# A change to a kernel

A Trainium2 kernel in Tile for eight cores. Each change is traced through the code before it is run; then its result is given, and at the end why.

## The inputs

From the reference program:

~~~python
kernel_name = 'mk_flamingo_gated_d1_seqx_r4_3bbf6c'
~~~

The reference program's inputs, by name, type and shape, before any split over the cores:

~~~text
x: bfloat16 [16, 256, 256]
ctx_1024: bfloat16 [16, 256, 256]
g_xattn: bfloat16 [1]
g_ffn: bfloat16 [1]
L0_xattn_Wq: bfloat16 [256, 256]
L0_xattn_bq: bfloat16 [256]
L0_xattn_Wk: bfloat16 [256, 256]
L0_xattn_bk: bfloat16 [256]
L0_xattn_Wv: bfloat16 [256, 256]
L0_xattn_bv: bfloat16 [256]
L0_xattn_Wo: bfloat16 [256, 256]
L0_xattn_bo: bfloat16 [256]
L0_ffn_w_router: bfloat16 [256, 8]
L0_ffn_w1: bfloat16 [8, 256, 512]
L0_ffn_w3: bfloat16 [8, 256, 512]
L0_ffn_w2: bfloat16 [8, 512, 256]
L0_ffn_ws1: bfloat16 [256, 512]
L0_ffn_ws3: bfloat16 [256, 512]
L0_ffn_ws2: bfloat16 [512, 256]
~~~

## The kernel

This version passes the check below.

~~~python
from concourse import mybir
import concourse.bass as bass
dt = mybir.dt
AF = mybir.ActivationFunctionType
ALU = mybir.AluOpType
AX = mybir.AxisListType
BF, F32 = dt.bfloat16, dt.float32
CAP = 96.0
UNSAFE_SQ = (4.0 * 60.0) ** 2
def input_shard_spec():
    ax = ("core_a", "core_b", "hbm")
    return {"x": (ax, None, None), "ctx_1024": (ax, None, None)}
def kernel(tc, ins, outs):
    nc = tc.nc
    x, ctx, out = ins["x"], ins["ctx_1024"], outs[0]
    w = {k[3:]: v for k, v in ins.items() if k.startswith("L0_")}
    with (
        tc.sbuf_pool(name="cst", bufs=1) as C,
        tc.sbuf_pool(name="wk", bufs=3) as W,
        tc.psum_pool(name="ps2", bufs=2) as P2,
        tc.psum_pool(name="ps3", bufs=3) as P3,
        tc.psum_pool(name="ps1", bufs=1) as P1,
    ):
        ones = C.tile([128, 128], BF, name="ones")
        nc.vector.memset(ones[:], 1.0)
        zrow = C.tile([128, 512], BF, name="zrow")
        nc.vector.memset(zrow[:], 0.0)
        ident = C.tile([128, 128], BF, name="ident")
        nc.gpsimd.affine_select(out=ident[:], in_=ones[:], compare_op=ALU.is_equal, fill=0.0, base=0,
                                pattern=[[-1, 128]], channel_multiplier=1)
        mhalf = C.tile([128, 2], F32, name="mhalf")
        nc.vector.memset(mhalf[:], -0.5)
        wn = {nm: C.tile([128, 2, 256], BF, name=nm + "_n") for nm in ("Wk", "Wq", "Wv", "Wo")}
        x_sb = C.tile([128, 2, 2, 256], BF, name="x_sb")
        c_sb = C.tile([128, 2, 2, 256], BF, name="c_sb")
        def ldw(eng, nm):
            eng.dma_start(out=wn[nm][:], in_=w["xattn_" + nm][:, :].rearrange("(t p) d -> p t d", p=128))
        def ldc(eng, b):
            eng.dma_start(out=c_sb[:, b], in_=ctx[b].rearrange("(t p) d -> p t d", p=128))
        def ldx(eng, g):
            eng.dma_start(out=x_sb[:, g], in_=x[:, g * 128:(g + 1) * 128, :].rearrange("b p d -> p b d"))
        bqr = C.tile([1, 256], BF, name="bqr")
        bvb = C.tile([128, 256], BF, name="bvb")
        bob = C.tile([128, 256], BF, name="bob")
        gx = C.tile([128, 2], BF, name="gx")
        wr = C.tile([128, 2, 8], BF, name="wr")
        ldx(nc.sync, 0)
        ldc(nc.scalar, 0)
        ldw(nc.sync, "Wk")
        ldw(nc.scalar, "Wq")
        warm = C.tile([128, 2], F32, name="warm")
        nc.scalar.activation(warm[:], mhalf[:], AF.Exp)
        nc.sync.dma_start(out=bqr[:], in_=w["xattn_bq"][None, :])
        ldw(nc.sync, "Wv")
        nc.sync.dma_start(out=bvb[:], in_=w["xattn_bv"][None, :].to_broadcast([128, 256]))
        ldc(nc.sync, 1)
        ldx(nc.sync, 1)
        nc.sync.dma_start(out=gx[:, 0:1], in_=ins["g_xattn"][None, :].to_broadcast([128, 1]))
        nc.sync.dma_start(out=gx[:, 1:2], in_=ins["g_ffn"][None, :].to_broadcast([128, 1]))
        ldw(nc.sync, "Wo")
        nc.sync.dma_start(out=bob[:], in_=w["xattn_bo"][None, :].to_broadcast([128, 256]))
        nc.sync.dma_start(out=wr[:], in_=w["ffn_w_router"][:, :].rearrange("(k p) e -> p k e", p=128))
        ws1 = C.tile([128, 2, 512], BF, name="ws1")
        ws3 = C.tile([128, 2, 512], BF, name="ws3")
        ws2 = C.tile([128, 4, 256], BF, name="ws2")
        nc.sync.dma_start(out=ws1[:], in_=w["ffn_ws1"][:, :].rearrange("(k p) h -> p k h", p=128))
        nc.sync.dma_start(out=ws3[:], in_=w["ffn_ws3"][:, :].rearrange("(k p) h -> p k h", p=128))
        nc.sync.dma_start(out=ws2[:], in_=w["ffn_ws2"][:, :].rearrange("(k p) d -> p k d", p=128))
        w1 = C.tile([128, 8, 2, 512], BF, name="w1")
        w3 = C.tile([128, 8, 2, 512], BF, name="w3")
        w2 = C.tile([128, 8, 4, 256], BF, name="w2")
        for e in range(8):
            nc.sync.dma_start(out=w1[:, e], in_=w["ffn_w1"][e].rearrange("(k p) h -> p k h", p=128))
            nc.sync.dma_start(out=w3[:, e], in_=w["ffn_w3"][e].rearrange("(k p) h -> p k h", p=128))
            nc.sync.dma_start(out=w2[:, e], in_=w["ffn_w2"][e].rearrange("(k p) d -> p k d", p=128))
        pm = P1.tile([128, 512], F32, name="pm", tag="o")
        def warm_pe(n, cols=512):
            for _ in range(n):
                nc.tensor.matmul(pm[:, 0:cols], ones[:], zrow[:, 0:cols], start=True, stop=True)
        warm_pe(6)
        V = C.tile([128, 2, 2, 16, 17], BF, name="V")
        nc.gpsimd.memset(V[:, :, :, :, 16:17], 1.0)
        hb = C.tile([128, 8], BF, name="hb")
        with nc.allow_low_precision("sums of zeros and a single one"):
            nc.vector.tensor_reduce(hb[:], ident[:].rearrange("p (j d) -> p j d", d=16), axis=AX.X, op=ALU.add)
        mcol = C.tile([128, 2], F32, name="mcol")
        nc.vector.tensor_reduce(mcol[:], hb[:].rearrange("p (i r) -> p r i", r=2), axis=AX.X, op=ALU.add)
        ltri = C.tile([128, 128], BF, name="ltri")
        nc.gpsimd.affine_select(out=ltri[:], in_=ones[:], compare_op=ALU.is_gt, fill=0.0, base=0,
                                pattern=[[1, 128]], channel_multiplier=-1)
        iota1 = C.tile([128, 128], BF, name="iota1")
        nc.gpsimd.iota(iota1[:], pattern=[[1, 128]], base=1, channel_multiplier=0, allow_small_or_imprecise_dtypes=True)
        bcol = C.tile([128, 2], F32, name="bcol")
        tg = C.tile([128, 2], F32, name="tg")
        def tr(dst, src):
            nc.tensor.transpose(dst, src, ident[:])
        def copy(eng, dst, src):
            if eng == "a":
                nc.scalar.copy(dst, src)
            else:
                nc.vector.tensor_copy(dst, src)
        def wT(nm, eng, scale=None, P=P3, tag="m"):
            t = C.tile([128, 2, 256], BF, name=nm + "_T")
            pt = P.tile([128, 2, 2, 128], BF, name="pt", tag=tag)
            for k in range(2):
                for r in range(2):
                    tr(pt[:, k, r, :], wn[nm][:, r, k * 128:(k + 1) * 128])
            if scale is not None:
                nc.vector.tensor_scalar(t[:], pt[:].rearrange("p k r f -> p k (r f)"), scale, None, ALU.mult)
            else:
                copy(eng, t[:], pt[:].rearrange("p k r f -> p k (r f)"))
            return t
        def transT(srcs, dst, eng):
            pt = P3.tile([128, 2, 2, 128], BF, name="pt", tag="m")
            for i, s in enumerate(srcs):
                for k in range(2):
                    tr(pt[:, k, i, :], s[:, k * 128:(k + 1) * 128])
            copy(eng, dst, pt[:].rearrange("p k r f -> p k (r f)"))
        def layernorm(src, dst, eng=None):
            n = src.shape[1]
            st = W.tile([128, n, 6], F32, name="st", tag="st")
            mv = W.tile([128, n, 2], F32, name="mv", tag="mv")
            for i in range(n):
                nc.vector.bn_stats(st[:, i, :], src[:, i, :])
                nc.vector.bn_aggr(mv[:, i, :], st[:, i, :])
            ve = W.tile([128, n], F32, name="ve", tag="ve")
            nc.vector.tensor_scalar(ve[:], mv[:, :, 1], 1e-5, None, ALU.add)
            rs = W.tile([128, n], F32, name="rs", tag="rs")
            nc.gpsimd.tensor_tensor(rs[:], ve[:], mhalf[:, 0:n], ALU.pow)
            for i in range(n):
                (eng or nc.vector).tensor_scalar(dst[:, i, :], src[:, i, :], mv[:, i, 0:1], rs[:, i:i + 1], ALU.subtract, ALU.mult)
        kT = C.tile([128, 2, 2, 256], BF, name="kT")
        qr = C.tile([128, 2, 2, 256], BF, name="qr")
        qT = C.tile([128, 2, 2, 2, 2, 128], BF, name="qT")
        xn = C.tile([128, 2, 2, 256], BF, name="xn")
        cT = C.tile([128, 2, 2, 256], BF, name="cT")
        xnT = C.tile([128, 2, 2, 256], BF, name="xnT")
        def kproj(b, h, eng):
            pp = P3.tile([128, 256], F32, name="pp", tag="m")
            for k in range(2):
                nc.tensor.matmul(pp[:], wkT[:, k, h * 128:(h + 1) * 128], cT[:, b, k, :], start=k == 0, stop=k == 1)
            copy(eng, kT[:, b, h], pp[:])
        def vproj(b):
            pp = P3.tile([128, 2, 256], F32, name="pp", tag="m")
            for t in range(2):
                for k in range(2):
                    nc.tensor.matmul(pp[:, t, :], cT[:, b, k, t * 128:(t + 1) * 128], wvT[:, k, :], start=k == 0, stop=k == 1)
            for t in range(2):
                nc.vector.tensor_tensor(V[:, b, t, :, 0:16], pp[:, t].rearrange("p (h d) -> p h d", d=16),
                                        bvb[:].rearrange("p (h d) -> p h d", d=16), ALU.add)
        def xtrans(g, bs, eng):
            n = len(bs)
            pt = P3.tile([128, 2, n * 128], BF, name="pt", tag="m")
            for i, b in enumerate(bs):
                for k in range(2):
                    tr(pt[:, k, i * 128:(i + 1) * 128], xn[:, g, b, k * 128:(k + 1) * 128])
            copy(eng, xnT[:, g, :, bs[0] * 128:(bs[0] + n) * 128], pt[:])
        def qproj(g, bs, h, eng):
            n = len(bs) * 128
            cols = slice(bs[0] * 128, bs[0] * 128 + n)
            pp = P3.tile([128, n], F32, name="pp", tag="m")
            for k in range(2):
                nc.tensor.matmul(pp[:], wqT[:, k, h * 128:(h + 1) * 128], xnT[:, g, k, cols], start=k == 0, stop=k == 1)
            if eng == "a":
                nc.scalar.activation(qr[:, g, h, cols], pp[:], AF.Identity, bias=bcol[:, h:h + 1])
            else:
                nc.vector.tensor_scalar(qr[:, g, h, cols], pp[:], bcol[:, h:h + 1], None, ALU.add)
            for par in range(2):
                nc.vector.tensor_scalar(qT[:, g, par, h].rearrange("p b t -> p (b t)")[:, cols], qr[:, g, h, cols],
                                        mcol[:, par:par + 1], None, ALU.mult)
        x2 = C.tile([128, 2, 2, 256], F32, name="x2")
        xb = C.tile([128, 2, 2, 256], F32, name="xb")
        xn2 = C.tile([128, 2, 2, 256], BF, name="xn2")
        xn2T = C.tile([128, 2, 2, 256], BF, name="xn2T")
        pos, pTs = {}, {}
        def S(j):
            g, b, h, ip = j // 8, (j // 4) % 2, (j // 2) % 2, 2 * (j % 2)
            ps = P2.tile([128, 2, 2, 2, 128], F32, name="ps", tag="s")
            for kc in range(2):
                for i in range(2):
                    r = 32 * (ip + i)
                    nc.tensor.matmul(ps[:, i, kc], kT[r:r + 32, b, h, kc * 128:(kc + 1) * 128],
                                     qT[r:r + 32, g, :, h, b, :], start=True, stop=True)
            pT = W.tile([128, 2, 2, 2, 128], BF, name="pT", tag="pT", bufs=4)
            nc.scalar.activation(pT[:], ps[:], AF.Exp, scale=0.25)
            pTs[j] = pT
        def PV(j):
            b, h, ip = (j // 4) % 2, (j // 2) % 2, 2 * (j % 2)
            if j % 4 == 0:
                pos[j // 4] = P1.tile([128, 16, 17], F32, name="po", tag="o")
            po, pT = pos[j // 4], pTs[j]
            for i in range(2):
                for par in range(2):
                    hd = h * 8 + 2 * (ip + i) + par
                    for kc in range(2):
                        nc.tensor.matmul(po[:, hd, :], pT[:, i, kc, par, :], V[:, b, kc, hd, :], start=kc == 0, stop=kc == 1)
        ons, oTs = {}, {}
        def norm(u):
            po = pos[u]
            rec = W.tile([128, 16], F32, name="rec", tag="rec")
            nc.vector.reciprocal(rec[:], po[:, :, 16])
            on = W.tile([128, 256], BF, name="on", tag="on")
            nc.vector.tensor_tensor(on[:].rearrange("p (h d) -> p h d", d=16), po[:, :, 0:16],
                                    rec[:].unsqueeze(2).to_broadcast([128, 16, 16]), ALU.mult)
            ons[u] = on
        def post1a(u):
            g, b = u // 2, u % 2
            on = ons[u]
            pt = P3.tile([128, 256], BF, name="pt", tag="m")
            for k in range(2):
                tr(pt[:, k * 128:(k + 1) * 128], on[:, k * 128:(k + 1) * 128])
            oT = W.tile([128, 256], BF, name="oT", tag="oT")
            nc.vector.tensor_copy(oT[:], pt[:])
            oTs[u] = oT
        def post1b(u):
            g, b = u // 2, u % 2
            oT = oTs[u]
            pw = P3.tile([128, 256], F32, name="pw", tag="m")
            for k in range(2):
                nc.tensor.matmul(pw[:], oT[:, k * 128:(k + 1) * 128], woT[:, k, :], start=k == 0, stop=k == 1)
            nc.vector.tensor_tensor(x2[:, g, b, :], pw[:], xb[:, g, b, :], ALU.add)
            layernorm(x2[:, g, b:b + 1, :], xn2[:, g, b:b + 1, :])
        lgs = [C.tile([128, 2, 8], F32, name=f"lg{g}") for g in range(2)]
        def post2(u):
            g, b = u // 2, u % 2
            pt2 = P3.tile([128, 2, 128], BF, name="pt2", tag="m")
            for k in range(2):
                tr(pt2[:, k, :], xn2[:, g, b, k * 128:(k + 1) * 128])
            nc.vector.tensor_copy(xn2T[:, g, :, b * 128:(b + 1) * 128], pt2[:])
            pl = P3.tile([128, 8], F32, name="pl", tag="m")
            for k in range(2):
                nc.tensor.matmul(pl[:], xn2T[:, g, k, b * 128:(b + 1) * 128], wr[:, k, :], start=k == 0, stop=k == 1)
            nc.vector.tensor_copy(lgs[g][:, b, :], pl[:])
        M = C.tile([128, 2, 2, 8], BF, name="M")
        cwb = C.tile([128, 2, 2, 8], BF, name="cwb")
        rks = [C.tile([128, 2, 8], F32, name=f"rk{g}") for g in range(2)]
        cw2 = C.tile([128, 2, 2, 8], F32, name="cw2")
        csort = C.tile([128, 2, 8], F32, name="csort")
        ctop = C.tile([128, 2, 8], F32, name="ctop")
        code = C.tile([1, 2], dt.int32, name="code")
        codes = [None, None]
        frac8 = C.tile([128, 8], F32, name="frac8")
        nc.gpsimd.iota(frac8[:], pattern=[[1, 8]], base=0, channel_multiplier=0, allow_small_or_imprecise_dtypes=True)
        unsafe = C.tile([1, 1], F32, name="unsafe")
        def bounds():
            sqk = C.tile([128, 2, 2, 256], BF, name="sqk")
            sqq = C.tile([128, 2, 2, 256], BF, name="sqq")
            for b in range(2):
                nc.gpsimd.tensor_tensor(sqk[:, b], kT[:, b], kT[:, b], ALU.mult)
            for g in range(2):
                nc.gpsimd.tensor_tensor(sqq[:, g], qr[:, g], qr[:, g], ALU.mult)
            pb = P3.tile([128, 2, 8, 8], F32, name="pb", tag="m")
            for i, sq in enumerate((sqk, sqq)):
                for j in range(8):
                    nc.tensor.matmul(pb[:, i, j, :], sq[:, j // 4, (j // 2) % 2, (j % 2) * 128:(j % 2 + 1) * 128], hb[:], start=True, stop=True)
            mk = W.tile([128, 2], BF, name="mk", tag="mk")
            nc.vector.tensor_reduce(mk[:], pb[:].rearrange("p i j h -> p i (j h)"), axis=AX.X, op=ALU.max)
            pk = P3.tile([1, 2, 128], F32, name="pk", tag="m")
            for i in range(2):
                nc.tensor.matmul(pk[:, i, :], mk[:, i:i + 1], ident[:], start=True, stop=True)
            kk = W.tile([1, 2], F32, name="kk", tag="kk")
            nc.vector.tensor_reduce(kk[:], pk[:], axis=AX.X, op=ALU.max)
            nc.vector.tensor_scalar(unsafe[:], kk[:, 0:1], kk[:, 1:2], UNSAFE_SQ, ALU.mult, ALU.is_gt)
            nc.vector.tensor_scalar(unsafe[:], unsafe[:], 4.0, None, ALU.mult)
        def flags(g):
            pn = P3.tile([128, 8], F32, name="pn", tag="m")
            for b in range(2):
                nc.tensor.matmul(pn[:], ones[:], M[:, g, b, :], start=b == 0, stop=b == 1)
            nc.vector.scalar_tensor_tensor(csort[:, g], frac8[:], 1.0 / 16.0, pn[:], ALU.mult, ALU.add)
            cf = W.tile([1, 9], F32, name="cf", tag="cf")
            nc.vector.tensor_scalar(cf[:, 0:8], csort[0:1, g], CAP + 0.75, None, ALU.is_gt)
            nc.vector.tensor_copy(cf[:, 8:9], unsafe[:])
            cs = W.tile([1, 1], F32, name="cs", tag="cs")
            nc.vector.tensor_reduce(cs[:], cf[:], axis=AX.X, op=ALU.add)
            nc.vector.tensor_copy(code[:, g:g + 1], cs[:])
            codes[g] = nc.values_load(code[0:1, g:g + 1], min_val=0, max_val=12)
        def overflow(g, i):
            nc.vector.max(ctop[:, g], csort[:, g])
            sel = W.tile([128, 8], F32, name="sel", tag="sel")
            nc.vector.tensor_scalar(sel[:], csort[:, g], ctop[:, g, i:i + 1], None, ALU.is_equal)
            tmp = W.tile([128, 2, 8], F32, name="tmp", tag="tmp")
            ei = W.tile([128, 1], F32, name="ei", tag="ei")
            nc.vector.tensor_tensor(tmp[:, 0], sel[:], frac8[:], ALU.mult)
            nc.vector.tensor_reduce(ei[:], tmp[:, 0], axis=AX.X, op=ALU.add)
            eint = W.tile([1, 1], dt.int32, name="eint", tag="eint")
            nc.vector.tensor_copy(eint[:], ei[0:1, :])
            e = nc.tensor.value_load(eint[0:1, 0:1], min_val=0, max_val=7)
            rki = W.tile([128, 2], F32, name="rki", tag="rki")
            cwi = W.tile([128, 2], BF, name="cwi", tag="cwi")
            for src, dst in ((rks[g][:], rki), (cwb[:, g], cwi)):
                nc.vector.tensor_tensor(tmp[:], src, sel[:].unsqueeze(1).to_broadcast([128, 2, 8]), ALU.mult)
                with nc.allow_low_precision("one nonzero term"):
                    nc.vector.tensor_reduce(dst[:], tmp[:], axis=AX.X, op=ALU.add)
            G = W.tile([128, 2, 128], BF, name="Go", tag="Go", bufs=1)
            for t in range(2):
                nc.vector.tensor_scalar(G[:, t], iota1[:], CAP, rki[:, t:t + 1], ALU.add, ALU.is_equal)
            px = P3.tile([128, 2, 128], F32, name="pxo", tag="m")
            for k in range(2):
                for t in range(2):
                    nc.tensor.matmul(px[:, k], xn2[:, g, t, k * 128:(k + 1) * 128], G[:, t], start=t == 0, stop=t == 1)
            xo = W.tile([128, 2, 128], BF, name="xo", tag="xo", bufs=1)
            nc.vector.tensor_copy(xo[:], px[:])
            pc = P3.tile([128, 1], F32, name="pco", tag="m")
            for t in range(2):
                nc.tensor.matmul(pc[:], G[:, t], cwi[:, t:t + 1], start=t == 0, stop=t == 1)
            cs = W.tile([128, 1], F32, name="cso", tag="cso")
            nc.vector.tensor_scalar(cs[:], pc[:], tg3[:, 2:3], None, ALU.mult)
            pg = P3.tile([128, 2, 128], BF, name="pgo", tag="m")
            for t in range(2):
                tr(pg[:, t], G[:, t])
            gt = W.tile([128, 2, 128], BF, name="gto", tag="gto", bufs=1)
            nc.vector.tensor_copy(gt[:], pg[:])
            p = P2.tile([128, 2, 4, 128], F32, name="p", tag="s")
            for wi, wt in enumerate((w1, w3)):
                wf = wt[:].rearrange("p e k h -> p (e k h)")
                for c in range(4):
                    for k in range(2):
                        nc.tensor.matmul(p[:, wi, c], wf[:, bass.ds(e * 1024 + (k * 512 + c * 128), 128)], xo[:, k],
                                         start=k == 0, stop=k == 1)
            h = W.tile([128, 4, 128], BF, name="h", tag="h")
            act_mul(h[:], p[:, 0], p[:, 1], [128, 4, 128], False, None)
            py = P3.tile([128, 256], F32, name="py", tag="m")
            wf = w2[:].rearrange("p e c d -> p (e c d)")
            for c in range(4):
                nc.tensor.matmul(py[:], h[:, c], wf[:, bass.ds(e * 1024 + c * 256, 256)], start=c == 0, stop=c == 3)
            ys = W.tile([128, 256], BF, name="ys", tag="ys")
            nc.vector.tensor_scalar(ys[:], py[:], cs[:], None, ALU.mult)
            for t in range(2):
                nc.tensor.matmul(accs[g][:, t, :], gt[:, t], ys[:], start=False, stop=True, skip_group_check=True)
        def redo(g):
            for b in range(2):
                po = P3.tile([128, 16, 17], F32, name="po", tag="m")
                for hd in range(16):
                    h, i, par = hd // 8, (hd % 8) // 2, hd % 2
                    ps = P2.tile([128, 256], F32, name="psq", tag="s")
                    nc.tensor.matmul(ps[:], qT[32 * i:32 * i + 32, g, par, h, b, :], kT[32 * i:32 * i + 32, b, h, :], start=True, stop=True)
                    mx = W.tile([128, 1], F32, name="mx", tag="mx")
                    nc.vector.tensor_reduce(mx[:], ps[:], axis=AX.X, op=ALU.max)
                    nc.vector.tensor_scalar(mx[:], mx[:], -0.25, None, ALU.mult)
                    pe = W.tile([128, 256], BF, name="pe", tag="on")
                    nc.scalar.activation(pe[:], ps[:], AF.Exp, bias=mx[:], scale=0.25)
                    pt = P3.tile([128, 2, 128], BF, name="pt", tag="m")
                    for k in range(2):
                        tr(pt[:, k], pe[:, k * 128:(k + 1) * 128])
                    pT = W.tile([128, 2, 128], BF, name="pTr", tag="oT")
                    nc.vector.tensor_copy(pT[:], pt[:])
                    for k in range(2):
                        nc.tensor.matmul(po[:, hd, :], pT[:, k], V[:, b, k, hd, :], start=k == 0, stop=k == 1)
                u = 2 * g + b
                pos[u] = po
                norm(u)
                post1a(u)
                post1b(u)
                post2(u)
            route(g)
            nc.vector.tensor_scalar(cw2[:, g], cwb[:, g], tg3[:, 2:3], None, ALU.mult)
            for cp in range(2):
                SG1(g, cp, False)
            SG2(g, accs[g])
            for e in range(8):
                hs = W.tile([128, 4, 256], BF, name="hs", tag="hs")
                for cp in range(2):
                    p = P2.tile([128, 2, 2, 256], F32, name="p", tag="s")
                    for wi, wt in enumerate((w1, w3)):
                        for ci in range(2):
                            c = cp * 2 + ci
                            for k in range(2):
                                nc.tensor.matmul(p[:, wi, ci, :], wt[:, e, k, c * 128:(c + 1) * 128], xn2T[:, g, k, :],
                                                 start=k == 0, stop=k == 1)
                    act_mul(hs[:, cp * 2:cp * 2 + 2, :], p[:, 0], p[:, 1], [128, 2, 256], False, None)
                for t in range(2):
                    py = P3.tile([128, 256], F32, name="py", tag="m")
                    for c in range(4):
                        nc.tensor.matmul(py[:], hs[:, c, t * 128:(t + 1) * 128], w2[:, e, c, :], start=c == 0, stop=c == 3)
                    nc.vector.scalar_tensor_tensor(x2[:, g, t, :], py[:], cw2[:, g, t, e:e + 1], x2[:, g, t, :], ALU.mult, ALU.add)
        def route(g):
            lg = lgs[g]
            m8 = W.tile([128, 2, 8], F32, name="m8", tag="m8")
            for b in range(2):
                nc.vector.max(m8[:, b, :], lg[:, b, :])
            nc.vector.tensor_tensor(M[:, g], lg[:], m8[:, :, 1:2].to_broadcast([128, 2, 8]), ALU.is_ge)
            pr = P3.tile([128, 2, 8], F32, name="pr", tag="m")
            nc.tensor.matmul(pr[:, 0, :], ltri[:], M[:, g, 0, :], start=True, stop=True)
            nc.tensor.matmul(pr[:, 1, :], ltri[:], M[:, g, 1, :], start=True, stop=False)
            nc.tensor.matmul(pr[:, 1, :], ones[:], M[:, g, 0, :], start=False, stop=True)
            df = W.tile([128, 2, 8], F32, name="df", tag="df")
            nc.vector.tensor_tensor(df[:], lg[:], m8[:, :, 0:1].to_broadcast([128, 2, 8]), ALU.subtract)
            ex = W.tile([128, 2, 8], F32, name="ex", tag="ex")
            nc.scalar.activation(ex[:], df[:], AF.Exp)
            rk = rks[g]
            nc.vector.scalar_tensor_tensor(rk[:], pr[:], 1.0, M[:, g], ALU.add, ALU.mult)
            sm = W.tile([128, 2], F32, name="sm", tag="sm")
            nc.vector.tensor_reduce(sm[:], ex[:], axis=AX.X, op=ALU.add)
            rc = W.tile([128, 2], F32, name="rc", tag="rc")
            nc.vector.reciprocal(rc[:], sm[:])
            nc.vector.tensor_tensor(ex[:], ex[:], M[:, g], ALU.mult)
            nc.vector.tensor_tensor(cwb[:, g], ex[:], rc[:].unsqueeze(2).to_broadcast([128, 2, 8]), ALU.mult)
        def act_mul(h_out, p1, p3, shape, tanh_form, scal):
            sl = W.tile(shape, BF, name="sl", tag="sl")
            if tanh_form:
                nc.scalar.activation(sl[:], p1, AF.Tanh, scale=0.5)
                u = W.tile(shape, BF, name="u", tag="u")
                nc.vector.scalar_tensor_tensor(u[:], sl[:], 1.0, p1, ALU.add, ALU.mult)
                sl = u
            else:
                nc.scalar.activation(sl[:], p1, AF.Silu)
            if scal is None:
                nc.vector.tensor_tensor(h_out, p3, sl[:], ALU.mult)
            else:
                nc.vector.scalar_tensor_tensor(h_out, p3, scal, sl[:], ALU.mult, ALU.mult)
        accs, hss = {}, {}
        def SG1(g, cp, tanh_form):
            if cp == 0:
                hss[g] = W.tile([128, 4, 256], BF, name="hs", tag="hs")
            hs = hss[g]
            p = P2.tile([128, 2, 2, 256], F32, name="p", tag="s")
            for wi, wt in enumerate((ws1, ws3)):
                for ci in range(2):
                    c = cp * 2 + ci
                    for k in range(2):
                        nc.tensor.matmul(p[:, wi, ci, :], wt[:, k, c * 128:(c + 1) * 128], xn2T[:, g, k, :],
                                         start=k == 0, stop=k == 1)
            act_mul(hs[:, cp * 2:cp * 2 + 2, :], p[:, 0], p[:, 1], [128, 2, 256], tanh_form, tg3[:, 1:2] if tanh_form else tg3[:, 0:1])
        def SG2(g, acc=None):
            if acc is None:
                acc = (P1 if g else P3).tile([128, 2, 256], F32, name="acc", tag="mo"[g])
                accs[g] = acc
            nc.tensor.matmul(acc[:].rearrange("p a b -> p (a b)"), zrow[0:1, 0:128], zrow[0:1, :], start=True, stop=False, skip_group_check=True)
            hs = hss[g]
            for t in range(2):
                for c in range(4):
                    nc.tensor.matmul(acc[:, t, :], hs[:, c, t * 128:(t + 1) * 128], ws2[:, c, :], start=False, stop=False,
                                     skip_group_check=True)
        Gs = [C.tile([128, 2, 8, 128], BF, name=f"G{g}") for g in range(2)]
        GTs = [C.tile([128, 8, 2, 128], BF, name=f"GT{g}") for g in range(2)]
        xgs = [C.tile([128, 2, 2, 512], BF, name=f"xg{g}") for g in range(2)]
        csls = [C.tile([128, 8], F32, name=f"csl{g}") for g in range(2)]
        def Gbuild(g, hf):
            for e in range(4 * hf, 4 * hf + 4):
                for t in range(2):
                    nc.vector.tensor_scalar(Gs[g][:, t, e, :], iotc[:], rks[g][:, t, e:e + 1], None, ALU.is_equal)
        def gather(g, hf):
            px = P2.tile([128, 2, 512], F32, name="px", tag="s")
            for k in range(2):
                for t in range(2):
                    nc.tensor.matmul(px[:, k, :], xn2[:, g, t, k * 128:(k + 1) * 128],
                                     Gs[g][:, t, 4 * hf:4 * hf + 4, :].rearrange("p e r -> p (e r)"), start=t == 0, stop=t == 1)
                copy("av"[k], xgs[g][:, hf, k], px[:, k])
        def gslot(g, ntanh):
            pc = P3.tile([128, 8], F32, name="pc", tag="m")
            for e in range(8):
                for t in range(2):
                    nc.tensor.matmul(pc[:, e:e + 1], Gs[g][:, t, e, :], cwb[:, g, t, e:e + 1], start=t == 0, stop=t == 1)
            if ntanh:
                nc.vector.tensor_scalar(csls[g][:, 0:ntanh], pc[:, 0:ntanh], tg3[:, 0:1], None, ALU.mult)
            nc.vector.tensor_scalar(csls[g][:, ntanh:8], pc[:, ntanh:8], tg3[:, 2:3], None, ALU.mult)
        def gtrans(g, hf, eng):
            pg = P3.tile([128, 4, 2, 128], BF, name="pg", tag="m")
            for e in range(4):
                for t in range(2):
                    tr(pg[:, e, t, :], Gs[g][:, t, 4 * hf + e, :])
            copy(eng, GTs[g][:, 4 * hf:4 * hf + 4], pg[:])
        hts, yss = {}, {}
        def G1(g, e, tanh_form):
            p = P2.tile([128, 2, 4, 128], F32, name="p", tag="s")
            for wi, wt in enumerate((w1[:, e], w3[:, e])):
                for c in range(4):
                    for k in range(2):
                        nc.tensor.matmul(p[:, wi, c, :], wt[:, k, c * 128:(c + 1) * 128],
                                         xgs[g][:, e // 4, k, (e % 4) * 128:(e % 4 + 1) * 128], start=k == 0, stop=k == 1)
            h = W.tile([128, 4, 128], BF, name="h", tag="h")
            act_mul(h[:], p[:, 0], p[:, 1], [128, 4, 128], tanh_form, None)
            hts[g, e] = h
        def G2(g, e):
            h = hts[g, e]
            py = P3.tile([128, 256], F32, name="py", tag="m")
            for c in range(4):
                nc.tensor.matmul(py[:], h[:, c, :], w2[:, e, c, :], start=c == 0, stop=c == 3)
            ys = W.tile([128, 256], BF, name="ys", tag="ys")
            nc.scalar.mul(ys[:], py[:], csls[g][:, e:e + 1])
            yss[g, e] = ys
        def SC(g, e):
            for t in range(2):
                nc.tensor.matmul(accs[g][:, t, :], GTs[g][:, e, t, :], yss[g, e][:], start=False, stop=e == 7 and t == 1, skip_group_check=True)
        mine = C.tile([128, 2, 2, 256], BF, name="mine")
        every = [C.tile([128, 8, 512], BF, name=f"every{g}") for g in range(2)]
        def finish(g):
            def total():
                nc.vector.tensor_tensor(mine[:, g], accs[g][:], x2[:, g], ALU.add)
            total()
            with tc.If(codes[g] > 0):
                with tc.If(codes[g] > 3) as c:
                    redo(g)
                with c.Else():
                    overflow(g, 0)
                    with tc.If(codes[g] > 1):
                        overflow(g, 1)
                        with tc.If(codes[g] > 2):
                            overflow(g, 2)
                total()
            with tc.collective(replica_groups=[list(range(8))], shared_outs=[every[g][:]], sems=1) as cc:
                (recv,) = cc.sems
                cc.remote_dma_broadcast_einops(every[g][:], mine[:, g].rearrange("p t d -> p (t d)"),
                                               remote_sem=recv, repeat="R p f -> S p R f")
                cc.wait_inc(recv, 16, acquire=[every[g][:]])
            for b in range(2):
                nc.sync.dma_start(out=out[:, g * 128:(g + 1) * 128, :].rearrange("(r b) p d -> b p r d", b=2)[b],
                                  in_=every[g][:].rearrange("p r (b d) -> b p r d", b=2)[b])
        iotc = C.tile([128, 128], BF, name="iotc")
        nc.vector.tensor_scalar(iotc[:], iota1[:], 96.5, None, ALU.is_lt)
        nc.vector.tensor_tensor(iotc[:], iotc[:], iota1[:], ALU.mult)
        nc.vector.tensor_scalar(iotc[:], iotc[:], 0.25, None, ALU.max)
        transT([c_sb[:, 0, t, :] for t in range(2)], cT[:, 0], "a")
        layernorm(x_sb[:, 0, 0:1], xn[:, 0, 0:1])
        wkT = wT("Wk", "v")
        wqT = wT("Wq", "a", P=P2, tag="s")
        xtrans(0, (0,), "v")
        warm_pe(1, 128)
        for h in range(2):
            nc.tensor.matmul(pm[:, h:h + 1], bqr[:, h * 128:(h + 1) * 128], ones[0:1, 0:1], start=True, stop=True)
        nc.vector.tensor_copy(bcol[:], pm[:, 0:2])
        kproj(0, 0, "a")
        wvT = wT("Wv", "v", P=P2, tag="s")
        qproj(0, (0,), 0, "v")
        S(0)
        kproj(0, 1, "a")
        qproj(0, (0,), 1, "v")
        S(1)
        transT([c_sb[:, 1, t, :] for t in range(2)], cT[:, 1], "v")
        layernorm(x_sb[:, 0, 1:2], xn[:, 0, 1:2])
        vproj(0)
        S(2)
        xtrans(0, (1,), "v")
        PV(0)
        kproj(1, 0, "v")
        S(3)
        qproj(0, (1,), 0, "v")
        PV(1)
        kproj(1, 1, "v")
        qproj(0, (1,), 1, "v")
        S(4)
        PV(2)
        vproj(1)
        S(5)
        PV(3)
        norm(0)
        nc.scalar.activation(tg[:], gx[:], AF.Tanh)
        tg3 = C.tile([128, 3], F32, name="tg3")
        for i, s in enumerate((1.0 / 3.0, 1.0 / 6.0, 2.0 / 3.0)):
            nc.gpsimd.tensor_scalar(tg3[:, i:i + 1], tg[:, 1:2], s, None, ALU.mult)
        tbo = C.tile([128, 256], F32, name="tbo")
        nc.gpsimd.tensor_scalar(tbo[:], bob[:], tg[:, 0:1], None, ALU.mult)
        nc.gpsimd.tensor_tensor(xb[:, 0, 0, :], tbo[:], x_sb[:, 0, 0, :], ALU.add)
        woT = wT("Wo", "v", scale=tg[:, 0:1])
        S(6)
        PV(4)
        post1a(0)
        layernorm(x_sb[:, 1], xn[:, 1], nc.gpsimd)
        S(7)
        PV(5)
        post1b(0)
        for g, b in ((0, 1), (1, 0), (1, 1)):
            nc.gpsimd.tensor_tensor(xb[:, g, b, :], tbo[:], x_sb[:, g, b, :], ALU.add)
        xtrans(1, (0, 1), "v")
        PV(6)
        qproj(1, (0, 1), 0, "v")
        qproj(1, (0, 1), 1, "v")
        bounds()
        S(8)
        PV(7)
        norm(1)
        post2(0)
        S(9)
        PV(8)
        post1a(1)
        S(10)
        PV(9)
        post1b(1)
        S(11)
        PV(10)
        post2(1)
        S(12)
        PV(11)
        norm(2)
        route(0)
        SG1(0, 0, True)
        S(13)
        PV(12)
        post1a(2)
        Gbuild(0, 0)
        S(14)
        PV(13)
        post1b(2)
        SG1(0, 1, True)
        Gbuild(0, 1)
        flags(0)
        S(15)
        PV(14)
        post2(2)
        gather(0, 0)
        PV(15)
        norm(3)
        gather(0, 1)
        SG2(0)
        post1a(3)
        NT = 2
        G1(0, 0, True)
        post1b(3)
        gslot(0, NT)
        gtrans(0, 0, "a")
        G1(0, 1, True)
        G2(0, 0)
        post2(3)
        route(1)
        gtrans(0, 1, "a")
        G1(0, 2, NT > 2)
        G2(0, 1)
        SC(0, 0)
        Gbuild(1, 0)
        flags(1)
        for e in range(2, 8):
            if e < 7:
                G1(0, e + 1, False)
            else:
                SG1(1, 0, False)
            if e == 3:
                Gbuild(1, 1)
            G2(0, e)
            SC(0, e - 1)
            if e == 4:
                gather(1, 0)
            if e == 5:
                gather(1, 1)
            if e == 6:
                gslot(1, 0)
        SG1(1, 1, False)
        SC(0, 7)
        finish(0)
        gtrans(1, 0, "v")
        SG2(1)
        gtrans(1, 1, "v")
        G1(1, 0, False)
        for e in range(8):
            if e < 7:
                G1(1, e + 1, False)
            G2(1, e)
            if e > 0:
                SC(1, e - 1)
        SC(1, 7)
        finish(1)
~~~

## The check

Each version is built for the chip and then run in the instruction-level simulator with its race detector on. The run must end, and the outputs must be finite and agree with the reference within bounds. A version can fail by a data race, a semaphore race, a deadlock, NaN or inf, wrong values, a read of memory that it has not written, or a refusal by the build. The simulator fills memory that was never written with NaN and refuses most reads of bytes that still belong to an earlier tile. Tile gives a tile its slot at its first write; tiles of one tag take their slots in the order in which the code first writes them, while other ready work may be reordered; a deadlock over slots is found when the kernel is built. The race detector takes semaphore waits and drains, with what follows from them, as order. Queue order serves between TensorE's matmuls and transposes, except in the row-tile case below; on another engine it does not order a compute instruction's write after an earlier compute instruction's read, whatever the distance. It also counts as data races, when nothing orders them, two engines on one PSUM bank and 32-partition quadrant, reads included; two matmuls from different row tiles of one tiling mode into one bank and quadrant; and two Pool instructions in which different Q7 cores both read or both write the same 16 partitions, the cores being counted from each operand's start partition. A wait on an engine's compute instruction covers its earlier compute instructions. Most reads of SBUF or PSUM bytes last written under another tensor's name are refused, padding included.

## Change 1, to the kernel above

~~~diff
--- before.py
+++ after.py
@@ -60,15 +60,13 @@
         ldw(nc.sync, "Wo")
         nc.sync.dma_start(out=bob[:], in_=w["xattn_bo"][None, :].to_broadcast([128, 256]))
         nc.sync.dma_start(out=wr[:], in_=w["ffn_w_router"][:, :].rearrange("(k p) e -> p k e", p=128))
-        ws1 = C.tile([128, 2, 512], BF, name="ws1")
-        ws3 = C.tile([128, 2, 512], BF, name="ws3")
-        ws2 = C.tile([128, 4, 256], BF, name="ws2")
-        nc.sync.dma_start(out=ws1[:], in_=w["ffn_ws1"][:, :].rearrange("(k p) h -> p k h", p=128))
-        nc.sync.dma_start(out=ws3[:], in_=w["ffn_ws3"][:, :].rearrange("(k p) h -> p k h", p=128))
-        nc.sync.dma_start(out=ws2[:], in_=w["ffn_ws2"][:, :].rearrange("(k p) d -> p k d", p=128))
-        w1 = C.tile([128, 8, 2, 512], BF, name="w1")
-        w3 = C.tile([128, 8, 2, 512], BF, name="w3")
-        w2 = C.tile([128, 8, 4, 256], BF, name="w2")
+        w1 = C.tile([128, 9, 2, 512], BF, name="w1")
+        w3 = C.tile([128, 9, 2, 512], BF, name="w3")
+        w2 = C.tile([128, 9, 4, 256], BF, name="w2")
+        ws1, ws3, ws2 = w1[:, 8], w3[:, 8], w2[:, 8]
+        nc.sync.dma_start(out=ws1, in_=w["ffn_ws1"][:, :].rearrange("(k p) h -> p k h", p=128))
+        nc.sync.dma_start(out=ws3, in_=w["ffn_ws3"][:, :].rearrange("(k p) h -> p k h", p=128))
+        nc.sync.dma_start(out=ws2, in_=w["ffn_ws2"][:, :].rearrange("(k p) d -> p k d", p=128))
         for e in range(8):
             nc.sync.dma_start(out=w1[:, e], in_=w["ffn_w1"][e].rearrange("(k p) h -> p k h", p=128))
             nc.sync.dma_start(out=w3[:, e], in_=w["ffn_w3"][e].rearrange("(k p) h -> p k h", p=128))
@@ -234,9 +232,10 @@
         M = C.tile([128, 2, 2, 8], BF, name="M")
         cwb = C.tile([128, 2, 2, 8], BF, name="cwb")
         rks = [C.tile([128, 2, 8], F32, name=f"rk{g}") for g in range(2)]
-        cw2 = C.tile([128, 2, 2, 8], F32, name="cw2")
+        cw2 = C.tile([128, 2, 9], F32, name="cw2")
+        onr = C.tile([128, 2, 256], BF, name="onr")
         csort = C.tile([128, 2, 8], F32, name="csort")
-        ctop = C.tile([128, 2, 8], F32, name="ctop")
+        ctop = C.tile([128, 2, 16], F32, name="ctop")
         code = C.tile([1, 2], dt.int32, name="code")
         codes = [None, None]
         frac8 = C.tile([128, 8], F32, name="frac8")
@@ -275,9 +274,8 @@
             nc.vector.tensor_copy(code[:, g:g + 1], cs[:])
             codes[g] = nc.values_load(code[0:1, g:g + 1], min_val=0, max_val=12)
         def overflow(g, i):
-            nc.vector.max(ctop[:, g], csort[:, g])
             sel = W.tile([128, 8], F32, name="sel", tag="sel")
-            nc.vector.tensor_scalar(sel[:], csort[:, g], ctop[:, g, i:i + 1], None, ALU.is_equal)
+            nc.vector.tensor_scalar(sel[:], csort[:, g], ctop[:, g, bass.ds(i, 1)], None, ALU.is_equal)
             tmp = W.tile([128, 2, 8], F32, name="tmp", tag="tmp")
             ei = W.tile([128, 1], F32, name="ei", tag="ei")
             nc.vector.tensor_tensor(tmp[:, 0], sel[:], frac8[:], ALU.mult)
@@ -328,51 +326,69 @@
             for t in range(2):
                 nc.tensor.matmul(accs[g][:, t, :], gt[:, t], ys[:], start=False, stop=True, skip_group_check=True)
         def redo(g):
+            kf, qf = kT[:].rearrange("p b h t -> p (b h t)"), qT[:, g].rearrange("p r h b t -> p (r h b t)")
+            vf, of = V[:].rearrange("p b k h d -> p (b k h d)"), onr[:].rearrange("p b d -> p (b d)")
             for b in range(2):
-                po = P3.tile([128, 16, 17], F32, name="po", tag="m")
-                for hd in range(16):
-                    h, i, par = hd // 8, (hd % 8) // 2, hd % 2
-                    ps = P2.tile([128, 256], F32, name="psq", tag="s")
-                    nc.tensor.matmul(ps[:], qT[32 * i:32 * i + 32, g, par, h, b, :], kT[32 * i:32 * i + 32, b, h, :], start=True, stop=True)
-                    mx = W.tile([128, 1], F32, name="mx", tag="mx")
-                    nc.vector.tensor_reduce(mx[:], ps[:], axis=AX.X, op=ALU.max)
-                    nc.vector.tensor_scalar(mx[:], mx[:], -0.25, None, ALU.mult)
-                    pe = W.tile([128, 256], BF, name="pe", tag="on")
-                    nc.scalar.activation(pe[:], ps[:], AF.Exp, bias=mx[:], scale=0.25)
-                    pt = P3.tile([128, 2, 128], BF, name="pt", tag="m")
+                pma = P3.tile([128, 256], F32, name="pma", tag="m")
+                pmb = P3.tile([128, 2, 128], BF, name="pmb", tag="m")
+                with tc.For_i(0, 2) as h:
+                    po = P2.tile([128, 8, 17], F32, name="pr", tag="s")
+                    kh = W.tile([128, 256], BF, name="kh", tag="kh", bufs=1)
+                    qh = W.tile([128, 2, 128], BF, name="qh", tag="qh", bufs=1)
+                    vh = W.tile([128, 2, 8, 17], BF, name="vh", tag="vh", bufs=1)
+                    nc.vector.tensor_copy(kh[:], kf[:, bass.ds(h * 256 + b * 512, 256)])
+                    for par in range(2):
+                        nc.vector.tensor_copy(qh[:, par], qf[:, bass.ds(h * 256 + (par * 512 + b * 128), 128)])
                     for k in range(2):
-                        tr(pt[:, k], pe[:, k * 128:(k + 1) * 128])
-                    pT = W.tile([128, 2, 128], BF, name="pTr", tag="oT")
-                    nc.vector.tensor_copy(pT[:], pt[:])
-                    for k in range(2):
-                        nc.tensor.matmul(po[:, hd, :], pT[:, k], V[:, b, k, hd, :], start=k == 0, stop=k == 1)
+                        nc.vector.tensor_copy(vh[:, k].rearrange("p j d -> p (j d)"), vf[:, bass.ds(h * 136 + (b * 2 + k) * 272, 136)])
+                    for j in range(8):
+                        r, par = 32 * (j // 2), j % 2
+                        ps, pt = pma, pmb
+                        nc.tensor.matmul(ps[:], qh[r:r + 32, par], kh[r:r + 32], start=True, stop=True)
+                        mx = W.tile([128, 1], F32, name="mx", tag="mx")
+                        nc.vector.tensor_reduce(mx[:], ps[:], axis=AX.X, op=ALU.max)
+                        nc.vector.tensor_scalar(mx[:], mx[:], -0.25, None, ALU.mult)
+                        pe = W.tile([128, 256], BF, name="pe", tag="on")
+                        nc.scalar.activation(pe[:], ps[:], AF.Exp, bias=mx[:], scale=0.25)
+                        for k in range(2):
+                            tr(pt[:, k], pe[:, k * 128:(k + 1) * 128])
+                        pT = W.tile([128, 2, 128], BF, name="pTr", tag="oT")
+                        nc.vector.tensor_copy(pT[:], pt[:])
+                        for k in range(2):
+                            nc.tensor.matmul(po[:, j, :], pT[:, k], vh[:, k, j], start=k == 0, stop=k == 1)
+                    rec = W.tile([128, 8], F32, name="rec", tag="rec")
+                    nc.vector.reciprocal(rec[:], po[:, :, 16])
+                    nc.vector.tensor_tensor(of[:, bass.ds(h * 128 + b * 256, 128)].rearrange("p (h d) -> p h d", d=16), po[:, :, 0:16],
+                                            rec[:].unsqueeze(2).to_broadcast([128, 8, 16]), ALU.mult)
+            for b in range(2):
                 u = 2 * g + b
-                pos[u] = po
-                norm(u)
+                ons[u] = onr[:, b]
                 post1a(u)
                 post1b(u)
                 post2(u)
             route(g)
-            nc.vector.tensor_scalar(cw2[:, g], cwb[:, g], tg3[:, 2:3], None, ALU.mult)
-            for cp in range(2):
-                SG1(g, cp, False)
-            SG2(g, accs[g])
-            for e in range(8):
+            nc.vector.tensor_scalar(cw2[:, :, 0:8], cwb[:, g], tg3[:, 2:3], None, ALU.mult)
+            nc.vector.tensor_copy(cw2[:, :, 8:9], tg3[:, 0:1].unsqueeze(1).to_broadcast([128, 2, 1]))
+            w1f, w3f = (wt[:].rearrange("p e k h -> p (e k h)") for wt in (w1, w3))
+            w2f, cwf = w2[:].rearrange("p e c d -> p (e c d)"), cw2[:].rearrange("p t e -> p (t e)")
+            py2 = P3.tile([128, 2, 256], F32, name="py2", tag="m")
+            with tc.For_i(0, 9) as e:
                 hs = W.tile([128, 4, 256], BF, name="hs", tag="hs")
                 for cp in range(2):
                     p = P2.tile([128, 2, 2, 256], F32, name="p", tag="s")
-                    for wi, wt in enumerate((w1, w3)):
+                    for wi, wf in enumerate((w1f, w3f)):
                         for ci in range(2):
                             c = cp * 2 + ci
                             for k in range(2):
-                                nc.tensor.matmul(p[:, wi, ci, :], wt[:, e, k, c * 128:(c + 1) * 128], xn2T[:, g, k, :],
+                                nc.tensor.matmul(p[:, wi, ci, :], wf[:, bass.ds(e * 1024 + (k * 512 + c * 128), 128)], xn2T[:, g, k, :],
                                                  start=k == 0, stop=k == 1)
                     act_mul(hs[:, cp * 2:cp * 2 + 2, :], p[:, 0], p[:, 1], [128, 2, 256], False, None)
                 for t in range(2):
-                    py = P3.tile([128, 256], F32, name="py", tag="m")
+                    py = py2[:, t]
                     for c in range(4):
-                        nc.tensor.matmul(py[:], hs[:, c, t * 128:(t + 1) * 128], w2[:, e, c, :], start=c == 0, stop=c == 3)
-                    nc.vector.scalar_tensor_tensor(x2[:, g, t, :], py[:], cw2[:, g, t, e:e + 1], x2[:, g, t, :], ALU.mult, ALU.add)
+                        nc.tensor.matmul(py, hs[:, c, t * 128:(t + 1) * 128], w2f[:, bass.ds(e * 1024 + c * 256, 256)], start=c == 0, stop=c == 3)
+                    nc.vector.scalar_tensor_tensor(x2[:, g, t, :], py, cwf[:, bass.ds(e + t * 9, 1)], x2[:, g, t, :], ALU.mult, ALU.add)
+            nc.vector.tensor_copy(mine[:, g], x2[:, g])
         def route(g):
             lg = lgs[g]
             m8 = W.tile([128, 2, 8], F32, name="m8", tag="m8")
@@ -492,12 +508,10 @@
                 with tc.If(codes[g] > 3) as c:
                     redo(g)
                 with c.Else():
-                    overflow(g, 0)
-                    with tc.If(codes[g] > 1):
-                        overflow(g, 1)
-                        with tc.If(codes[g] > 2):
-                            overflow(g, 2)
-                total()
+                    nc.vector.max(ctop[:, g, 0:8], csort[:, g])
+                    with tc.For_i(0, codes[g]) as i:
+                        overflow(g, i)
+                    total()
             with tc.collective(replica_groups=[list(range(8))], shared_outs=[every[g][:]], sems=1) as cc:
                 (recv,) = cc.sems
                 cc.remote_dma_broadcast_einops(every[g][:], mine[:, g].rearrange("p t d -> p (t d)"),
~~~

### Trace

1. The hunks in order.
 - Weights: `ws1, ws3, ws2` stop being tiles and become row 8 of `w1`, `w3`, `w2`, which grow from 8 to 9 experts.
 - Tiles: `cw2` becomes `[128, 2, 9]` for one g at a time, `onr` is new, and `ctop` widens to 16 columns.
 - `overflow`: the `max` leaves it, and the scalar becomes `ctop[:, g, bass.ds(i, 1)]`.
 - `redo`, attention: a `For_i` over h with `pma`, `pmb` (tag "m"), `po` (tag "s"), `kh`, `qh`, `vh`; the result goes to `onr`.
 - `redo`, experts: a `For_i` over 9 experts with `py2` (tag "m"). The calls of `SG1` and `SG2` go; `mine` is written directly.
 - `finish`: `For_i(0, codes[g])` replaces nested Ifs; `total()` moves into the Else.

2. Weights as views. `w1[:, 8]` is `[128, 2, 512]`, and `ws1[:, k, c*128:...]` slices it as before. `w2[:, 8]` is `[128, 4, 256]`, matching `ws2[:, c, :]`. Bytes are unchanged: 9 × 2 × 512 × 2 = 18432 per partition, formerly 16384 + 2048. The DMAs write row 8 under the name `w1`, so reads and writes agree in name. Row 8 and rows 0 to 7 are disjoint. Growth elsewhere is `onr` 1024, `kh` 512, `qh` 512, `vh` 544 and a few small bytes, about 2.6 KiB. The large tiles are 54 KiB of weights, 16 KiB of `every`, 24 KiB of G, GT and xg, and many of 1 to 4 KiB. That is well short of the 208 KiB the Trainium skill gives as usable.

3. Offsets in the expert loop. For e = 0 the first slice of `w1f` is 0..127; for e = 4, k = 1, c = 2 it starts at 4096 + 768 = 4864, which is element [4, 1, 256]; for e = 8, k = 1, c = 3 it is 8192 + 896 = 9088..9215, and the row holds 9216. `w2f` ends at 8192 + 768 + 256 = 9216. `cwf` has 18 columns; e + 9t ends at 17. All are inside. `overflow` keeps e ≤ 7 and the same 1024 stride, so its slices still name the right expert.

4. Offsets in the attention loop. `kT[:, b, h]` starts at b·512 + h·256, as in `kf`. `qT[:, g]` is (par, h, b, t), strides 512, 256, 128, as in `qf`. `V` is (b, k, head, 17): (2b + k)·272 + h·136, ending at 816 + 136 + 136 = 1088, the full row. `of` uses b·256 + h·128. Head j of half h has rows 32·(j // 2) and parity j % 2, the same as the old `(hd % 8) // 2` and `hd % 2`. The copies start at partition 0 and keep every partition in place, so `qh[r:r + 32]` and `kh[r:r + 32]` share a row group.

5. Row tiles into one bank. Formerly `ps` rotated over two slots; now all eight score matmuls write `pma`. At j = 1 the row tile is 0; at j = 2 it is 32, same bank and quadrants. Can the two be unordered? Matmul j is read by the DVE max and the ACT `Exp`, and `tr(pt[:, k], pe...)` on PE reads `pe`, so PE waits for `Exp` j, which itself waited for matmul j and for the max through `mx`. Matmul j + 1 writes `pma`, which the max and `Exp` j read, so Tile makes it wait for both as write after read. The chain is matmul, wait, Exp, wait, next matmul: semaphores, not queue order alone. The last trip, j = 7, reaches the next loop trip through the back-edge barrier. No race.

6. Other PSUM use. `po` takes 8 × 17 × 4 = 544 bytes, one bank. Each head's group closes (k = 1 stops) before the next starts, so clearing bits hurts no open sum. `pmb` is rewritten at j + 1 after the `pT` copy, which Tile orders as write after read. `py2` is 2048 bytes, one bank: t = 0 is closed, then DVE reads half 0 while PE wants half 1 in the same bank. Tile tracks the bank within a tensor and serialises the pair. Each DVE instruction takes one PSUM tensor input.

7. Slots of "m", three. For g = 0 `accs[0]` holds one until the `total()` in the Else. `pma` and `pmb` take the other two; does anything in that loop want a fourth? `po` is in "s", and the loop opens no further "m" tile. For b = 1 the new pair needs the first pair released, and its last accessors lie in the b = 0 loop. Afterwards `pt`, `pw`, `pt2`, `pl`, `pr`, `py2` each come after the preceding one's reader. In `overflow`, `px`, `pc`, `pg`, `py` rotate over the same two slots, each copied out. "hs": `hss[1]` holds one of three, the loop tile another. "s": two slots, with `p` read out by `act_mul` before reuse. No cycle.

8. Tiles first written inside a loop but declared outside: `pma`, `pmb`, `py2`, `onr`. Each trip writes `pma`, `pmb` and `py2` before reading them, so no value crosses the back edge. `onr` gets columns b·256 + 0..127 at h = 0 and 128..255 at h = 1, so all 512 are written before `post1a` reads `onr[:, b]`. `on[:, k * 128:...]` slices that view as it did the tile.

9. Sums. Is the shared expert still weighted right? Formerly `SG1(g, cp, False)` multiplied by `tg3[:, 0:1]`; now row 8 runs unscaled and `cw2[:, :, 8:9]` holds `tg3[:, 0:1]`, applied to `py`. Same product, up to rounding. The copy's source `[128, 1, 1]` broadcast to `[128, 2, 1]` matches. `x2` is freshly rewritten by `post1b`, then takes nine additions, and `mine` is copied from it. `total()` no longer runs after `redo`, so `accs` is not counted twice. One shared `cw2` for both g is rewritten in the second redo after the first's reads, ordered by Tile.

10. The overflow loop. `codes[g]` is at most 12, so i ≤ 11 fits `ctop`'s 16 columns for a static bound check. At run time the Else has codes of 1 to 3, so i ≤ 2 and the columns 0 to 7 written by `max` suffice; columns 8 to 15 are never read. The trips do the same as the old nested Ifs. `accs` matmuls keep `start=False` on bits set earlier. `Go`, `xo`, `gto` with one buffer are written once per trip, with a barrier between trips.

11. Legality of register offsets. DVE now has dynamic tensor operands and dynamic `[P, 1]` scalars (`ctop`, `cwf`); formerly only PE had them. All are element aligned: BF offsets are whole elements, F32 scalars 4 bytes. All DVE operands start at partition 0, so the two-quadrant hang does not arise. Whether a pointer scalar may have a register-held address, the Trainium skill does not say; nor is the two-argument `For_i` printed anywhere else. This remains a builder question, not a fault shown by the code.

12. Semaphores. Every engine evaluates the same `codes[g]`, so all reach the loop barriers. The collective and its `recv` wait stay outside the branches, after them. No manual wait was removed.

13. Weighing. No fault follows from the lines. The riskiest new access is the row-tiled matmul into the single `pma`; the PE wait for the `Exp` that read `pma` closes it. Next comes the register-held scalar of step 11, left open. The forecast is a pass.

Verdict before the run: it passes the check (chance of passing: 72 in 100).

### Result

The version passed the check.

## Why change 1 passed

A near version deadlocked:

~~~text
concourse.bass_interp.DeadlockException: Deadlock detected!
Tile pt_1335 (needed by I-1307, BassTileLoopBlock from kernel.py::332) is waiting for a slot of tag 'm' of pool 'ps3' (bufs=3); only 1 of that tag's slots is held (by acc_869), but this control-flow block can't start until as many are free as its body uses.
If the tiles on a line above must be live at the same time, raise bufs= for their tag or give some of them another tag.
Core 0 deadlocked waiting for tile slot pt_1335 (space=PSUM, bytes=262144, tag=Some("m_ps3_104")) in instruction I-1307
[cut]
~~~

From that version to this one:

~~~diff
--- before.py
+++ after.py
@@ -330,6 +330,8 @@
             vf, of = V[:].rearrange("p b k h d -> p (b k h d)"), onr[:].rearrange("p b d -> p (b d)")
             for b in range(2):
+                pma = P3.tile([128, 256], F32, name="pma", tag="m")
+                pmb = P3.tile([128, 2, 128], BF, name="pmb", tag="m")
                 with tc.For_i(0, 2) as h:
-                    po = P3.tile([128, 8, 17], F32, name="pr", tag="m")
+                    po = P2.tile([128, 8, 17], F32, name="pr", tag="s")
                     kh = W.tile([128, 256], BF, name="kh", tag="kh", bufs=1)
                     qh = W.tile([128, 2, 128], BF, name="qh", tag="qh", bufs=1)
@@ -342,5 +344,5 @@
                     for j in range(8):
                         r, par = 32 * (j // 2), j % 2
-                        ps = P2.tile([128, 256], F32, name="psq", tag="s")
+                        ps, pt = pma, pmb
                         nc.tensor.matmul(ps[:], qh[r:r + 32, par], kh[r:r + 32], start=True, stop=True)
                         mx = W.tile([128, 1], F32, name="mx", tag="mx")
@@ -349,5 +351,4 @@
                         pe = W.tile([128, 256], BF, name="pe", tag="on")
                         nc.scalar.activation(pe[:], ps[:], AF.Exp, bias=mx[:], scale=0.25)
-                        pt = P3.tile([128, 2, 128], BF, name="pt", tag="m")
                         for k in range(2):
                             tr(pt[:, k], pe[:, k * 128:(k + 1) * 128])
@@ -371,4 +372,5 @@
             w1f, w3f = (wt[:].rearrange("p e k h -> p (e k h)") for wt in (w1, w3))
             w2f, cwf = w2[:].rearrange("p e c d -> p (e c d)"), cw2[:].rearrange("p t e -> p (t e)")
+            py2 = P3.tile([128, 2, 256], F32, name="py2", tag="m")
             with tc.For_i(0, 9) as e:
                 hs = W.tile([128, 4, 256], BF, name="hs", tag="hs")
@@ -383,8 +385,8 @@
                     act_mul(hs[:, cp * 2:cp * 2 + 2, :], p[:, 0], p[:, 1], [128, 2, 256], False, None)
                 for t in range(2):
-                    py = P3.tile([128, 256], F32, name="py", tag="m")
+                    py = py2[:, t]
                     for c in range(4):
-                        nc.tensor.matmul(py[:], hs[:, c, t * 128:(t + 1) * 128], w2f[:, bass.ds(e * 1024 + c * 256, 256)], start=c == 0, stop=c == 3)
-                    nc.vector.scalar_tensor_tensor(x2[:, g, t, :], py[:], cwf[:, bass.ds(e + t * 9, 1)], x2[:, g, t, :], ALU.mult, ALU.add)
+                        nc.tensor.matmul(py, hs[:, c, t * 128:(t + 1) * 128], w2f[:, bass.ds(e * 1024 + c * 256, 256)], start=c == 0, stop=c == 3)
+                    nc.vector.scalar_tensor_tensor(x2[:, g, t, :], py, cwf[:, bass.ds(e + t * 9, 1)], x2[:, g, t, :], ALU.mult, ALU.add)
             nc.vector.tensor_copy(mine[:, g], x2[:, g])
         def route(g):
~~~

The change could most easily have broken on the slots of tag "m" in pool `ps3` (three buffers), because the new `For_i` blocks sit where `acc` for g = 0 still holds one. The rule comes from the message: a control-flow block "can't start until as many are free as its body uses". In the near version the body of `with tc.For_i(0, 2) as h:` itself first wrote "m" tiles, `po` and `pt`. With `acc_869` holding one slot, the message says the block waits for tile `pt_1335` of tag 'm'. Two slots were free, so the body's demand exceeded two; the count itself is not printed.

The passing version cuts that demand to no more than the two free slots. Tile gives a tile its slot at its first write, and `pma` and `pmb`, though created before the h loop, are first written inside it; but `ps, pt = pma, pmb` reuses these two for all eight heads, and `po` moves to `P2`, tag "s". `py2` likewise gives the expert loop one "m" tile in place of two `py` tiles; the message does not name that loop.

The reuse keeps its order: the next head's score matmul, which every second time is from another row tile, rewrites `pma`, so it must wait for the `Exp` that read `ps` and comes after. The two halves of `py2` are ordered within one tensor by bank.

On a chip. No chip run of this version is shown, and a pass in the simulator leaves that open.

The trace in hindsight. The forecast was right. Step 7 decided it: it placed `accs[0]` in one of three "m" slots and noted that "the loop opens no further "m" tile". It reasoned by tile lifetimes and did not state the whole-block rule that the message gives; its `overflow` count, two slots rotating over four "m" tiles, is therefore less than a full proof under that rule, and the pass settles it. Step 5 closes the row-tile risk. The pass settles step 11's doubts for the build: the two-argument `For_i` and register-offset scalars were accepted. Whether the simulated run entered the arms that use them is not shown. Step 2's total rested on an estimate.

To carry over. When unrolled Tile code becomes a `For_i` body, count the slots per tag that the body itself takes against those free while outer tiles, here `acc`, stay live. Where tiles are hoisted and reused in the loop, check what orders each rewrite after the last read, row tiles included.
